# A change to a kernel

A Trainium2 kernel in Tile for eight cores. Each change is traced through the code before it is run; then its result is given, and at the end why.

## The inputs

From the reference program:

~~~python
kernel_name = 'mk_flamingo_gated_d1_seqx_r8_ee8ec2'
~~~

The reference program's inputs, by name, type and shape, before any split over the cores:

~~~text
x: bfloat16 [32, 128, 128]
ctx_1024: bfloat16 [32, 128, 128]
g_xattn: bfloat16 [1]
g_ffn: bfloat16 [1]
L0_xattn_Wqkv: bfloat16 [128, 384]
L0_xattn_bqkv: bfloat16 [384]
L0_xattn_Wqkv_aux: bfloat16 [128, 384]
L0_xattn_bqkv_aux: bfloat16 [384]
L0_xattn_Wo: bfloat16 [128, 128]
L0_xattn_bo: bfloat16 [128]
L0_xattn_g: bfloat16 [16]
L0_ffn_gate_w: bfloat16 [64, 128]
L0_ffn_gate_bias: bfloat16 [64]
L0_ffn_We_gate: bfloat16 [64, 128, 64]
L0_ffn_We_up: bfloat16 [64, 128, 64]
L0_ffn_We_down: bfloat16 [64, 64, 128]
L0_ffn_Ws_gate: bfloat16 [128, 64]
L0_ffn_Ws_up: bfloat16 [128, 64]
L0_ffn_Ws_down: bfloat16 [64, 128]
~~~

## The kernel

This version passes the check below.

~~~python
from contextlib import ExitStack, nullcontext
import concourse.bass as bass
import concourse.tile as tile
from concourse import mybir
from concourse.kernels.custom_comms.operand import get_peer_info
from concourse.libnrt import ArmIdentity
ACT = mybir.ActivationFunctionType
ALU = mybir.AluOpType
AX = mybir.AxisListType
ENG = mybir.EngineType
F32 = mybir.dt.float32
BF = mybir.dt.bfloat16
I32 = mybir.dt.int32
NB = 4
H = 16
DH = 8
D = 128
E = 64
NP = 32
NH = 2
HB = NB // NH
SCALE = 1.0 / (DH ** 0.5)
def input_shard_spec():
    c = ("core_a", "core_b", "hbm")
    return {"x": (c, None, None), "ctx_1024": (c, None, None)}
def _root_of(arm, n):
    want = arm.logical - arm.logical % 8
    base = int(arm) - int(arm) % 8
    for k in range(base, base + 8):
        a = ArmIdentity(k, n=n)
        if a.logical == want:
            return a
    raise AssertionError
def kernel(tc: tile.TileContext, ins: dict, outs: list) -> None:
    nc = tc.nc
    out = outs[0]
    ctx = ExitStack()
    with ctx:
        ctx.enter_context(nc.allow_low_precision(reason="bf16 operands"))
        cst = ctx.enter_context(tc.sbuf_pool(name="cst", bufs=1))
        wrk = ctx.enter_context(tc.sbuf_pool(name="wrk", bufs=2))
        moe = ctx.enter_context(tc.sbuf_pool(name="moe", bufs=6))
        hmp = ctx.enter_context(tc.sbuf_pool(name="hmp", bufs=14))
        dram = ctx.enter_context(tc.tile_pool(name="dram", bufs=1, space=bass.MemoryType.DRAM))
        pm = ctx.enter_context(tc.psum_pool(name="pm", bufs=2))
        cur = {}
        def open_pool(kind):
            if "cm" in cur:
                cur.pop("cm").__exit__(None, None, None)
            if kind:
                cur["n"] = cur.get("n", 0) + 1
                cur["cm"] = tc.psum_pool(name=f"pbig{cur['n']}", bufs=3 if kind == "att" else 6, reuse_waits="tile")
                cur["pool"] = cur["cm"].__enter__()
        open_pool("att")
        def big():
            return cur["pool"].tile([128, 2, 512], F32, name="big", tag="big")
        def bank():
            return cur["pool"].tile([128, 512], F32, name="bank", tag="bank")
        def misc(shape, dt=F32):
            return pm.tile(shape, dt, name="misc", tag="m")
        x_sb = cst.tile([128, NH, 2, D], BF, name="x_sb")
        c_sb = cst.tile([128, NH, 2, D], BF, name="c_sb")
        wq = cst.tile([128, 384], BF, name="wq")
        wa = cst.tile([128, 384], BF, name="wa")
        bcol = cst.tile([128, 2, 2], BF, name="bcol")
        bv = cst.tile([128, 2, D], BF, name="bv")
        bo = cst.tile([128, D], BF, name="bo")
        wo = cst.tile([128, D], BF, name="wo")
        gw = cst.tile([64, D], BF, name="gw")
        gb = cst.tile([128, E], BF, name="gb")
        gh = cst.tile([128, H], BF, name="gh")
        gx = cst.tile([128, 2], BF, name="gx")
        wg = cst.tile([128, E + 2, 64], BF, name="wg")
        wu = cst.tile([128, E + 2, 64], BF, name="wu")
        wd = cst.tile([128, NP + 1, D], BF, name="wd")
        def tok(ap):
            return ap.rearrange("b t d -> (b t) d").rearrange("(h p i) d -> p h (i d)", h=NH, i=2)
        def flat(t, h):
            return t[:, h].rearrange("p i d -> p (i d)")
        xin, cin = tok(ins["x"][:, :, :]), tok(ins["ctx_1024"][:, :, :])
        nc.sync.dma_start(out=flat(x_sb, 0), in_=xin[:, 0])
        nc.scalar.dma_start(out=c_sb[:].rearrange("p h i d -> p h (i d)"), in_=cin)
        nc.sync.dma_start(out=wq[:], in_=ins["L0_xattn_Wqkv"][:, :])
        nc.scalar.dma_start(out=wa[:], in_=ins["L0_xattn_Wqkv_aux"][:, :])
        for s, n in enumerate(("L0_xattn_bqkv", "L0_xattn_bqkv_aux")):
            nc.sync.dma_start(out=bcol[:, s, :], in_=ins[n][0:256].rearrange("(c p) -> p c", p=128))
        nc.sync.dma_start(out=gh[:], in_=ins["L0_xattn_g"][None, :].to_broadcast([128, H]))
        nc.sync.dma_start(out=flat(x_sb, 1), in_=xin[:, 1])
        nc.sync.dma_start(out=gx[:, 0:1], in_=ins["g_xattn"][None, :].to_broadcast([128, 1]))
        nc.sync.dma_start(out=gx[:, 1:2], in_=ins["g_ffn"][None, :].to_broadcast([128, 1]))
        for s, n in enumerate(("L0_xattn_bqkv", "L0_xattn_bqkv_aux")):
            nc.sync.dma_start(out=bv[:, s, :], in_=ins[n][256:384][None, :].to_broadcast([128, D]))
        nc.sync.dma_start(out=gw[:], in_=ins["L0_ffn_gate_w"][:, :])
        nc.sync.dma_start(out=bo[:], in_=ins["L0_xattn_bo"][None, :].to_broadcast([128, D]))
        nc.sync.dma_start(out=wo[:], in_=ins["L0_xattn_Wo"][:, :])
        nc.sync.dma_start(out=gb[:], in_=ins["L0_ffn_gate_bias"][None, :].to_broadcast([128, E]))
        nc.sync.dma_start(out=wg[:, E, :], in_=ins["L0_ffn_Ws_gate"][:, :])
        nc.sync.dma_start(out=wu[:, E, :], in_=ins["L0_ffn_Ws_up"][:, :])
        nc.sync.dma_start(out=wd[0:64, NP, :], in_=ins["L0_ffn_Ws_down"][:, :])
        for q in range(4):
            es = slice(q * 16, (q + 1) * 16)
            ps = slice(q * 8, (q + 1) * 8)
            nc.sync.dma_start(out=wg[:, es, :], in_=ins["L0_ffn_We_gate"][es, :, :].rearrange("e h f -> h e f"))
            nc.sync.dma_start(out=wu[:, es, :], in_=ins["L0_ffn_We_up"][es, :, :].rearrange("e h f -> h e f"))
            nc.sync.dma_start(out=wd[:, ps, :],
                              in_=ins["L0_ffn_We_down"][es, :, :].rearrange("(p two) f h -> (two f) p h", two=2))
        identb = cst.tile([128, 128], BF, name="identb")
        identf = cst.tile([128, 128], F32, name="identf")
        nc.vector.memset(identb[:], 0.0)
        mhalf = cst.tile([128, 2], F32, name="mhalf")
        nc.vector.memset(mhalf[:], -0.5)
        nc.gpsimd.affine_select(out=identb[:], in_=identb[:], compare_op=ALU.not_equal, fill=1.0, base=0,
                                pattern=[[-1, 128]], channel_multiplier=1)
        pidx = cst.tile([128, 1], I32, name="pidx")
        nc.gpsimd.iota(pidx[:], pattern=[[0, 1]], base=0, channel_multiplier=1)
        nc.gpsimd.memset(wg[:, E + 1, :], 0.0)
        nc.gpsimd.memset(wu[:, E + 1, :], 0.0)
        nc.gpsimd.memset(wd[64:128, NP, :], 0.0)
        jidx = cst.tile([128, 1], I32, name="jidx")
        jf = cst.tile([128, 1], F32, name="jf")
        jm = cst.tile([128, 4], BF, name="jm")
        warm = cst.tile([128, 1], F32, name="warm")
        nc.scalar.activation(warm[:], mhalf[:, 0:1], ACT.Exp)
        xnT = cst.tile([128, NB, 128], BF, name="xnT")
        cT = cst.tile([128, NB, 128], BF, name="cT")
        qbd = cst.tile([128, NB, 4, 128], BF, name="qbd")
        kT = cst.tile([128, 2, NB, 128], BF, name="kT")
        vau = cst.tile([128, 2, NB, H, DH + 1], BF, name="vau")
        xb = cst.tile([128, NH, 2, D], F32, name="xb")
        x1 = cst.tile([128, NH, 2, D], F32, name="x1")
        xhT = cst.tile([128, NH, 2, 128], BF, name="xhT")
        cwb = cst.tile([128, NH, NP, 256], BF, name="cwb")
        fin = cst.tile([128, NH, 2, D], BF, name="fin")
        every = cst.tile([128, 8, NH, 256], BF, name="every")
        for s in range(2):
            nc.vector.memset(vau[:, s, :, :, DH], 1.0)
        bcf = cst.tile([128, 2, 2], F32, name="bcf")
        gt = cst.tile([128, H], F32, name="gt")
        gate = cst.tile([128, 2, H], F32, name="gate")
        tg = cst.tile([128, 2], F32, name="tg")
        def ln_stats(src):
            st = wrk.tile([128, 2, 6], F32, name="st", tag="st")
            mv = wrk.tile([128, 2, 2], F32, name="mv", tag="mv")
            ve = wrk.tile([128, 2], F32, name="ve", tag="ve")
            rs = wrk.tile([128, 2], F32, name="rs", tag="rs")
            for i in range(2):
                nc.vector.bn_stats(st[:, i, :], src[:, i, :])
            for i in range(2):
                nc.vector.bn_aggr(mv[:, i, :], st[:, i, :])
            nc.vector.tensor_scalar(ve[:], mv[:, :, 1], 1e-5, None, op0=ALU.add)
            nc.gpsimd.tensor_tensor(rs[:], ve[:], mhalf[:], op=ALU.pow)
            return mv, rs
        def ln_apply(src, dst, mv, rs):
            for i in range(2):
                nc.vector.tensor_scalar(dst[:, i, :], src[:, i, :], mv[:, i, 0:1], rs[:, i:i + 1],
                                        op0=ALU.subtract, op1=ALU.mult)
        def t2(ap):
            return ap.rearrange("p (b t) -> p b t", b=HB)
        def evac_t(engine, dst, pt, h):
            o = dst[:, 2 * h:2 * h + 2, :].rearrange("d b (i p) -> d i b p", i=2)
            engine(o, pt[:].rearrange("d i (b p) -> d i b p", b=2))
        def transpose2(src, ident, dt):
            pt = misc([128, 2, 128], dt)
            for i in range(2):
                nc.tensor.transpose(pt[:, i, :], src[:, i, :], ident[:])
            return pt
        def project(src, w, h, with_q):
            bs = slice(2 * h, 2 * h + 2)
            ps = big()
            if with_q:
                nc.tensor.matmul(ps[:, 0, 0:256], lhsT=w[:, 0:128], rhs=src[:, bs, :], start=True, stop=True)
            nc.tensor.matmul(ps[:, 0, 256:512], lhsT=w[:, 128:256], rhs=src[:, bs, :], start=True, stop=True)
            for b in range(HB):
                nc.tensor.matmul(ps[:, 1, b * 128:(b + 1) * 128], lhsT=src[:, 2 * h + b, :], rhs=w[:, 256:384],
                                 start=True, stop=True)
            return ps
        def evac_v(k, h, ps):
            nc.vector.tensor_tensor(vau[:, k, 2 * h:2 * h + 2, :, 0:DH],
                                    ps[:, 1, 0:256].rearrange("p (b h d) -> p b h d", b=HB, h=H),
                                    gate[:, k, :].unsqueeze(1).unsqueeze(3).to_broadcast([128, HB, H, DH]), op=ALU.mult)
        def evac_k(k, h, ps, act):
            o, i = kT[:, k, 2 * h:2 * h + 2, :], t2(ps[:, 0, 256:512])
            if act:
                nc.scalar.activation(o, i, ACT.Identity, bias=bcf[:, k, 1:2])
            else:
                nc.vector.tensor_scalar(o, i, bcf[:, k, 1:2], None, op0=ALU.add)
        def evac_q(ps):
            qT = wrk.tile([128, 2, 128], BF, name="qT", tag="qT")
            nc.vector.tensor_scalar(qT[:], t2(ps[:, 0, 0:256]), bcf[:, 0, 0:1], None, op0=ALU.add)
            return qT
        def mask_q(b, qT):
            nc.vector.tensor_tensor(qbd[:, b], qT[:, b % 2].unsqueeze(1).to_broadcast([128, 4, 128]),
                                    jm[:].unsqueeze(2).to_broadcast([128, 4, 128]), op=ALU.mult)
        def project_second(mv, rs):
            xn = wrk.tile([128, 2, D], BF, name="xn", tag="xn")
            ln_apply(x_sb[:, 1], xn, mv, rs)
            yield from hold(3)
            pt = transpose2(xn, identb, BF)
            evac_t(nc.vector.tensor_copy, xnT, pt, 1)
            yield from hold(1)
            ps = project(xnT, wq, 1, True)
            qT = evac_q(ps)
            evac_k(0, 1, ps, False)
            evac_v(0, 1, ps)
            mask_q(2, qT)
            yield
            mask_q(3, qT)
        rcp = cst.tile([128, NB, 2 * H], F32, name="rcp")
        atT = {}
        units = [(b, k, c) for b in range(NB) for k in (1, 0) for c in range(2)]
        sps, es, ts, ots = {}, {}, {}, {}
        last_e = {}
        def scores(n):
            if n >= len(units):
                return
            b, k, c = units[n]
            sps[n] = big()
            for m in range(2):
                r = slice(32 * (2 * c + m), 32 * (2 * c + m) + 32)
                nc.tensor.matmul(sps[n][:, m, :], lhsT=kT[r, k, b, :], rhs=qbd[r, b, :, :], start=True, stop=True)
        def exps(n):
            last_e[0] = es[n] = moe.tile([128, 8, 128], BF, name="e", tag="e")
            nc.scalar.activation(es[n][:], sps.pop(n)[:].rearrange("p a n -> p (a n)"), ACT.Exp)
        def values(n):
            b, k, c = units[n]
            if b not in ots:
                ots[b] = misc([128, 2, H, DH + 1])
            o = ots[b]
            e = es.pop(n)
            for m in range(8):
                hd = 8 * c + m
                nc.tensor.matmul(o[:, k, hd, :], lhsT=e[:, m, :], rhs=vau[:, k, b, hd, :], start=True, stop=True)
            if n % 4 == 3:
                normalize(b, o)
        def normalize(b, o):
            ts[b] = wrk.tile([128, 2, H * DH], F32, name="t", tag="t")
            of = o[:].rearrange("p s h e -> p (s h) e")
            with tc.high_priority():
                nc.vector.reciprocal(rcp[:, b, :], of[:, :, DH])
                nc.vector.tensor_tensor(ts[b][:].rearrange("p s (h d) -> p (s h) d", d=DH), of[:, :, 0:DH],
                                        rcp[:, b, :].unsqueeze(2).to_broadcast([128, 2 * H, DH]), op=ALU.mult)
        def urgent(h):
            return nullcontext() if h == 0 else tc.high_priority(offset=250)
        def combine(b):
            h, k2 = divmod(b, HB)
            if k2 == 0:
                atT[h] = wrk.tile([128, 2, 128], BF, name="atT", tag="atT")
            t = ts.pop(b)
            at = wrk.tile([128, D], BF, name="at", tag="at")
            with urgent(h):
                nc.vector.tensor_tensor(at[:], t[:, 0], t[:, 1], op=ALU.add)
            yield from hold(2)
            pt = misc([128, 128], BF)
            with urgent(h):
                nc.tensor.transpose(pt[:], at[:], identb[:])
                nc.vector.tensor_copy(atT[h][:, :, k2 * 64:(k2 + 1) * 64], pt[:].rearrange("c (i p) -> c i p", i=2))
            yield from hold(1)
            if k2 == HB - 1:
                outproj(h)
                yield
                yield from route(h)
        flag = cst.tile([1, 1], I32, name="flag")
        def check_range():
            n = NB * 2 * H
            r = rcp[:].rearrange("p b h -> p (b h)")
            lo = wrk.tile([128, n], F32, name="lo", tag="lo")
            nc.vector.tensor_scalar(lo[:], r, 1e20, None, op0=ALU.is_le)
            ok = wrk.tile([128, n], F32, name="ok", tag="ok")
            cnt = wrk.tile([128, 1], F32, name="cnt", tag="cnt")
            nc.vector.scalar_tensor_tensor(ok[:], r, 1e-30, lo[:], op0=ALU.is_ge, op1=ALU.mult, accum_out=cnt[:])
            cb = wrk.tile([128, 2], BF, name="cb", tag="cb")
            nc.vector.tensor_copy(cb[:, 0:1], cnt[:])
            nc.vector.memset(cb[:, 1:2], 1.0)
            pt = misc([1, 1])
            nc.tensor.matmul(pt[:], lhsT=cb[:, 0:1], rhs=cb[:, 1:2], start=True, stop=True)
            nc.vector.tensor_copy(flag[:], pt[:])
        def safe_attention(b):
            o = misc([128, 2, H, DH + 1])
            for k in range(2):
                for i in range(4):
                    r = slice(32 * i, 32 * i + 32)
                    st = big()
                    for j in range(4):
                        nc.tensor.matmul(st[:, 0, j * 128:(j + 1) * 128], lhsT=qbd[r, b, j, :], rhs=kT[r, k, b, :],
                                         start=True, stop=True)
                    sv = st[:, 0, :].rearrange("p (j k) -> p j k", j=4)
                    mx = wrk.tile([128, 4], F32, name="mx", tag="mx")
                    nc.vector.tensor_reduce(mx[:], sv, op=ALU.max, axis=AX.X)
                    sh = wrk.tile([128, 4, 128], F32, name="sh", tag="sh")
                    nc.vector.tensor_tensor(sh[:], sv, mx[:].unsqueeze(2).to_broadcast([128, 4, 128]), op=ALU.subtract)
                    e = wrk.tile([128, 4, 128], BF, name="eq", tag="eq")
                    nc.scalar.activation(e[:], sh[:], ACT.Exp)
                    pt = misc([128, 4, 128], BF)
                    for j in range(4):
                        nc.tensor.transpose(pt[:, j, :], e[:, j, :], identb[:])
                    et = wrk.tile([128, 4, 128], BF, name="et", tag="et")
                    nc.vector.tensor_copy(et[:], pt[:])
                    for j in range(4):
                        nc.tensor.matmul(o[:, k, 4 * i + j, :], lhsT=et[:, j, :], rhs=vau[:, k, b, 4 * i + j, :],
                                         start=True, stop=True)
            normalize(b, o)
        def hold(k):
            for _ in range(k):
                yield
        def outproj(h):
            pw = misc([128, 2, D])
            with urgent(h):
                for i in range(2):
                    nc.tensor.matmul(pw[:, i, :], lhsT=atT[h][:, i, :], rhs=wo[:], start=True, stop=True)
                nc.vector.scalar_tensor_tensor(x1[:, h], pw[:], tg[:, 0:1], xb[:, h], op0=ALU.mult, op1=ALU.add)
        act_open = [False, False]
        nd = [0]
        routed = [False, False]
        def route(h):
            xf = wrk.tile([128, HB, D], F32, name="xf", tag="xf")
            with urgent(h):
                mv, rs = ln_stats(x1[:, h])
            yield
            with urgent(h):
                ln_apply(x1[:, h], xf, mv, rs)
            yield from hold(4)
            pt = misc([128, HB, 128])
            xl = wrk.tile([128, HB, 128], BF, name="xl", tag="xl")
            with urgent(h):
                for i in range(HB):
                    nc.tensor.transpose(pt[:, i, :], xf[:, i, :], identf[:])
                nc.vector.tensor_copy(xhT[:, h], pt[:])
                nc.vector.tensor_tensor(xl[:], pt[:], xhT[:, h], op=ALU.subtract)
            yield from hold(2)
            pl = misc([128, HB, E])
            with urgent(h):
                for i in range(HB):
                    nc.tensor.matmul(pl[:, i, :], lhsT=xhT[:, h, i, :], rhs=gwT[:], start=True, stop=False)
                    nc.tensor.matmul(pl[:, i, :], lhsT=xl[:, i, :], rhs=gwT[:], start=False, stop=True)
            sg = wrk.tile([128, HB, E], F32, name="sg", tag="sg")
            while not act_open[h]:
                yield
            th = wrk.tile([128, HB, E], F32, name="th", tag="th")
            nc.scalar.activation(th[:], pl[:], ACT.Tanh, scale=0.5)
            yield
            sc = wrk.tile([128, HB, E], F32, name="sc", tag="sc")
            gs = wrk.tile([128, HB, 8], F32, name="gs", tag="gs")
            g8 = wrk.tile([128, HB, 8, 8], F32, name="g8", tag="g8")
            t8 = wrk.tile([128, HB, 8], F32, name="t8", tag="t8")
            gm = wrk.tile([128, HB, 8], F32, name="gm", tag="gm")
            mk = wrk.tile([128, HB, E], F32, name="mk", tag="mk")
            m8 = wrk.tile([128, HB, 8], F32, name="m8", tag="m8")
            w = wrk.tile([128, HB, E], F32, name="w", tag="w")
            den = wrk.tile([128, HB], F32, name="den", tag="den")
            rd = wrk.tile([128, HB], F32, name="rd", tag="rd")
            wb = wrk.tile([128, HB, E], BF, name="wb", tag="wb")
            nc.gpsimd.tensor_scalar(sg[:], th[:], 0.5, 0.5, op0=ALU.mult, op1=ALU.add)
            two = range(HB)
            with (tc.high_priority() if h == 0 else urgent(h)):
                for i in two:
                    nc.vector.scalar_tensor_tensor(sc[:, i], th[:, i], 0.5, gbf[:], op0=ALU.mult, op1=ALU.add)
                for i in two:
                    for g in range(8):
                        nc.vector.max(g8[:, i, g, :], sc[:, i, g * 8:(g + 1) * 8])
                for i in two:
                    nc.vector.tensor_tensor(gs[:, i], g8[:, i, :, 0], g8[:, i, :, 1], op=ALU.add)
                for i in two:
                    nc.vector.max(t8[:, i], gs[:, i])
                for i in two:
                    nc.vector.tensor_tensor(gm[:, i], gs[:, i], t8[:, i, 3:4].to_broadcast([128, 8]), op=ALU.is_ge)
                for i in two:
                    nc.vector.tensor_scalar(gm[:, i], gm[:, i], 1e30, -1e30, op0=ALU.mult, op1=ALU.add)
                for i in two:
                    nc.vector.tensor_tensor(mk[:, i].rearrange("p (g e) -> p g e", g=8), sc[:, i].rearrange("p (g e) -> p g e", g=8),
                                            gm[:, i].unsqueeze(2).to_broadcast([128, 8, 8]), op=ALU.add)
                for i in two:
                    nc.vector.max(m8[:, i], mk[:, i])
                for i in two:
                    nc.vector.scalar_tensor_tensor(w[:, i], mk[:, i], m8[:, i, 7:8], sg[:, i],
                                                   op0=ALU.is_ge, op1=ALU.mult, accum_out=den[:, i:i + 1])
                for i in two:
                    nc.vector.tensor_scalar(rd[:, i:i + 1], den[:, i:i + 1], 1e-20, 0.4, op0=ALU.add, op1=ALU.mult)
                for i in two:
                    nc.vector.reciprocal(rd[:, i:i + 1], rd[:, i:i + 1])
                for i in two:
                    nc.vector.tensor_scalar(wb[:, i], w[:, i], rd[:, i:i + 1], None, op0=ALU.mult)
            yield from hold(5)
            pt = misc([64, HB, 128], BF)
            wT = wrk.tile([64, HB * 128], BF, name="wT", tag="wT")
            with urgent(h):
                for i in range(HB):
                    nc.tensor.transpose(pt[:, i, :], wb[:, i, :], identb[:])
                nc.vector.tensor_copy(wT[:], pt[:].rearrange("e b t -> e (b t)"))
            nd[0] += 1
            wdr = dram.tile([E, HB * 128], BF, name=f"wdr{nd[0]}")
            nc.sync.dma_start(out=wdr[:], in_=wT[:])
            for lo, hi in ((0, 2), (2, 8), (8, 18), (18, 32)):
                for two in range(2):
                    src = wdr[:].rearrange("(p two) t -> two p t", two=2)[two, lo:hi, :]
                    nc.sync.dma_start(out=cwb[two * 64:two * 64 + 64, h, lo:hi, :],
                                      in_=src.unsqueeze(0).to_broadcast([64, hi - lo, HB * 128]))
            routed[h] = True
        NG = NP // 2 + 1
        glist = [(h, g) for h in range(NH) for g in range(NG)]
        gus, ss, us, hms = {}, {}, {}, {}
        ybox = []
        def pairs_of(g):
            return (NP,) if g == 0 else (2 * g - 2, 2 * g - 1)
        def gate_up(n):
            if n >= len(glist):
                return
            h, g = glist[n]
            gus[n] = (bank(), bank())
            for t, w in ((0, wg), (1, wu)):
                for k, p in enumerate(pairs_of(g)):
                    nc.tensor.matmul(gus[n][t][:, k * 256:(k + 1) * 256],
                                     lhsT=w[:, 2 * p:2 * p + 2, :].rearrange("h e f -> h (e f)"),
                                     rhs=xhT[:, h], start=True, stop=True)
        def silu_mul(n, copy, pool=False):
            h, g = glist[n]
            w = 256 * len(pairs_of(g))
            gu = gus.pop(n)
            s = moe.tile([128, 512], BF, name="s", tag="s")
            nc.scalar.activation(s[:, 0:w], gu[0][:, 0:w], ACT.Silu)
            uin = gu[1][:, 0:w]
            if copy:
                uc = moe.tile([128, 512], BF, name="uc", tag="uc")
                nc.scalar.copy(uc[:, 0:w], uin)
                uin = uc[:, 0:w]
            us[n] = hmp.tile([128, 512], BF, name="u", tag="u")
            (nc.gpsimd if pool else nc.vector).tensor_tensor(us[n][:, 0:w], uin, s[:, 0:w], op=ALU.mult)
        def weigh(n, pool):
            h, g = glist[n]
            if g == 0:
                hms[n] = us.pop(n)
                return
            hms[n] = hmp.tile([128, 512], BF, name="hm", tag="hm")
            p = pairs_of(g)[0]
            eng = nc.gpsimd if pool else nc.vector
            eng.tensor_tensor(hms[n][:], us.pop(n)[:], cwb[:, h, p:p + 2, :].rearrange("p k t -> p (k t)"), op=ALU.mult)
        def down(n):
            h, g = glist[n]
            if not ybox:
                ybox.append(misc([128, NH, 2, D]))
            y = ybox[0]
            hm = hms.pop(n)
            prs = pairs_of(g)
            for k, p in enumerate(prs):
                for i in range(2):
                    nc.tensor.matmul(y[:, h, i, :], lhsT=hm[:, k * 256 + i * 128:k * 256 + (i + 1) * 128], rhs=wd[:, p, :],
                                     start=n == 0 and k == 0 and i == 0, stop=g == NG - 1 and k == 1, skip_group_check=True)
            if g == NG - 1:
                nc.vector.scalar_tensor_tensor(fin[:, h], y[:, h], tg[:, 1:2], x1[:, h], op0=ALU.mult, op1=ALU.add)
        gwT = cst.tile([128, E], BF, name="gwT")
        gbf = cst.tile([128, E], F32, name="gbf")
        def prepare():
            nc.gpsimd.tensor_copy(identf[:], identb[:])
            nc.gpsimd.tensor_scalar(gbf[:], gb[:], 0.5, None, op0=ALU.add)
            ptg = misc([128, E], BF)
            nc.tensor.transpose(ptg[:], gw[:], identb[0:64, 0:64])
            nc.vector.tensor_copy(gwT[:], ptg[:])
            bg = cst.tile([128, 2, D], F32, name="bg")
            for s in range(2):
                nc.gpsimd.tensor_tensor(bg[:, s, :].rearrange("p (h d) -> p h d", d=DH),
                                        bv[:, s, :].rearrange("p (h d) -> p h d", d=DH),
                                        gate[:, s, :].unsqueeze(2).to_broadcast([128, H, DH]), op=ALU.mult)
            yield
            bs = cst.tile([128, D], BF, name="bs")
            nc.gpsimd.tensor_tensor(bs[:], bg[:, 0], bg[:, 1], op=ALU.add)
            yield
            yield
            pt = misc([128, 128], BF)
            nc.tensor.transpose(pt[:], bs[:], identb[:])
            bT = cst.tile([128, 128], BF, name="bT")
            nc.vector.tensor_copy(bT[:], pt[:])
            yield
            pc = misc([128, D])
            nc.tensor.matmul(pc[:], lhsT=bT[:], rhs=wo[:], start=True, stop=True)
            crow = cst.tile([128, D], F32, name="crow")
            nc.vector.tensor_tensor(crow[:], pc[:], bo[:], op=ALU.add)
            nc.vector.tensor_scalar(crow[:], crow[:], tg[:, 0:1], None, op0=ALU.mult)
            for h in range(NH):
                nc.gpsimd.tensor_tensor(xb[:, h], x_sb[:, h], crow[:].unsqueeze(1).to_broadcast([128, 2, D]), op=ALU.add)
        n_arm = 128
        with tc.collective(replica_groups=[list(range(8))], shared_outs=[every[:]], sems=NH) as cc:
            def ship():
                ovs = [out[:, :, :].rearrange("(r b) t d -> r (b t) d", r=8)[:, h * 256:(h + 1) * 256, :]
                       .rearrange("r (p i) d -> p r (i d)", i=2) for h in range(NH)]
                for arm in tc.SwitchCoreId([ENG.Pool, ENG.SP], n=n_arm):
                    root = _root_of(arm, n_arm)
                    rank = arm.logical % 8
                    if rank:
                        pi = get_peer_info(arm.pa, root.pa)
                        for h in range(NH):
                            cc.remote_dma(every[:, rank, h, :], flat(fin, h), remote_sem=cc.sems[h],
                                          pid=pi.peer_pid, routing_id=pi.peer_routing_id, dma_engine_mask=pi.peer_dma_mask)
                    else:
                        total = 0
                        for k in range(int(arm) - int(arm) % 8, int(arm) - int(arm) % 8 + 8):
                            a = ArmIdentity(k, n=n_arm)
                            if k != int(arm):
                                total += bin(get_peer_info(a.pa, root.pa).peer_dma_mask).count("1")
                        cc.wait_entry_barrier(synchronizes=[every[:]])
                        for h in range(NH):
                            nc.sync.dma_start(out=ovs[h][:, 0], in_=flat(fin, h))
                            cc.wait_inc(cc.sems[h], total, acquire=[every[:, :, h, :]])
                            nc.sync.dma_start(out=ovs[h][:, 1:8], in_=every[:, 1:8, h, :])
            jobs = []
            def step():
                for j in list(jobs):
                    try:
                        next(j)
                    except StopIteration:
                        jobs.remove(j)
            with tc.manual_schedule(engines={ENG.Activation, ENG.DVE, ENG.Pool, ENG.PE}):
                l0 = ln_stats(x_sb[:, 0])
                nc.vector.tensor_scalar(jidx[:], pidx[:], 3, 3, op0=ALU.logical_shift_right, op1=ALU.bitwise_and)
                nc.vector.tensor_copy(jf[:], jidx[:])
                for j in range(4):
                    nc.vector.tensor_scalar(jm[:, j:j + 1], jf[:], float(j), SCALE, op0=ALU.is_equal, op1=ALU.mult)
                evac_t(nc.scalar.copy, cT, transpose2(c_sb[:, 0], identb, BF), 0)
                pc0 = project(cT, wa, 0, False)
                evac_t(nc.scalar.copy, cT, transpose2(c_sb[:, 1], identb, BF), 1)
                xn0 = wrk.tile([128, 2, D], BF, name="xn", tag="xn")
                ln_apply(x_sb[:, 0], xn0, *l0)
                nc.vector.tensor_copy(bcf[:], bcol[:])
                nc.scalar.activation(gt[:], gh[:], ACT.Tanh, scale=0.5)
                evac_k(1, 0, pc0, True)
                evac_t(nc.vector.tensor_copy, xnT, transpose2(xn0, identb, BF), 0)
                px = project(xnT, wq, 0, True)
                pc1 = project(cT, wa, 1, False)
                evac_k(1, 1, pc1, True)
                for k in range(2):
                    nc.vector.tensor_scalar(gate[:, k, :], gt[:], k - 0.5, 0.5, op0=ALU.mult, op1=ALU.add)
                evac_v(1, 0, pc0)
                qT0 = evac_q(px)
                evac_k(0, 0, px, True)
                nc.scalar.activation(tg[:], gx[:], ACT.Tanh)
                mask_q(0, qT0)
                scores(0)
                evac_v(0, 0, px)
                l1 = ln_stats(x_sb[:, 1])
                evac_v(1, 1, pc1)
                mask_q(1, qT0)
                scores(1)
            with tc.manual_schedule(engines={ENG.Activation}):
                jobs.append(project_second(*l1))
                for n in range(len(units)):
                    scores(n + 2)
                    exps(n)
                    step()
                    if n >= 1:
                        values(n - 1)
                    if n >= 4 and n % 4 == 0:
                        jobs.append(combine(n // 4 - 1))
                    if n == 3:
                        jobs.append(prepare())
                    step()
                values(len(units) - 1)
            open_pool("moe")
            with tc.manual_schedule(engines={ENG.Activation}):
                nc.scalar.activation(warm[:], last_e[0][:, 0, 0:1], ACT.Silu)
                act_open[0] = True
                jobs.append(combine(NB - 1))
                while not routed[0]:
                    step()
                gate_up(0)
                gate_up(1)
                CL, DL = 5, 7
                on_pool = (2, 4, 6, 8, 10, 12, 14, 16, 19, 21, 23, 25, 27, 29)
                mul_on_pool = (1, 2, 3, 5, 6, 7, 9)
                NT = len(glist)
                for n in range(NT + DL):
                    gate_up(n + 2)
                    if n == 20:
                        check_range()
                    if n == 8:
                        act_open[1] = True
                    if n < NT:
                        silu_mul(n, n in mul_on_pool or (n % 2 == 1 and n < NT - 2), n in mul_on_pool)
                    step()
                    if 0 <= n - CL < NT:
                        m = n - CL
                        weigh(m, m in on_pool)
                    if 0 <= n - DL < NT:
                        down(n - DL)
                    step()
                open_pool(None)
            nok = nc.values_load(flag[0:1, 0:1], engines=[ENG.PE, ENG.Activation, ENG.DVE, ENG.Pool, ENG.SP],
                                 min_val=0, max_val=NB * 2 * H * 128)
            with tc.If(nok < NB * 2 * H * 128, preferred_fallthrough_block=False):
                open_pool("att")
                for b in range(NB):
                    safe_attention(b)
                    for _ in combine(b):
                        pass
                open_pool("moe")
                ybox.clear()
                for n in range(len(glist)):
                    gate_up(n)
                    silu_mul(n, False)
                    weigh(n, False)
                    down(n)
                open_pool(None)
            ship()
~~~

## The check

Each version is built for the chip and then run in the instruction-level simulator with its race detector on. The run must end, and the outputs must be finite and agree with the reference within bounds. A version can fail by a data race, a semaphore race, a deadlock, NaN or inf, wrong values, a read of memory that it has not written, or a refusal by the build. The simulator fills memory that was never written with NaN and refuses most reads of bytes that still belong to an earlier tile. Tile gives a tile its slot at its first write; tiles of one tag take their slots in the order in which the code first writes them, while other ready work may be reordered; a deadlock over slots is found when the kernel is built. The race detector takes semaphore waits and drains, with what follows from them, as order. Queue order serves between TensorE's matmuls and transposes, except in the row-tile case below; on another engine it does not order a compute instruction's write after an earlier compute instruction's read, whatever the distance. It also counts as data races, when nothing orders them, two engines on one PSUM bank and 32-partition quadrant, reads included; two matmuls from different row tiles of one tiling mode into one bank and quadrant; and two Pool instructions in which different Q7 cores both read or both write the same 16 partitions, the cores being counted from each operand's start partition. A wait on an engine's compute instruction covers its earlier compute instructions. Most reads of SBUF or PSUM bytes last written under another tensor's name are refused, padding included.

## Change 1, to the kernel above

~~~diff
--- before.py
+++ after.py
@@ -42,7 +42,7 @@
         moe = ctx.enter_context(tc.sbuf_pool(name="moe", bufs=6))
         hmp = ctx.enter_context(tc.sbuf_pool(name="hmp", bufs=14))
         dram = ctx.enter_context(tc.tile_pool(name="dram", bufs=1, space=bass.MemoryType.DRAM))
-        pm = ctx.enter_context(tc.psum_pool(name="pm", bufs=2))
+        pm = ctx.enter_context(tc.psum_pool(name="pm", bufs=1))
         cur = {}
         def open_pool(kind):
             if "cm" in cur:
@@ -56,8 +56,8 @@
             return cur["pool"].tile([128, 2, 512], F32, name="big", tag="big")
         def bank():
             return cur["pool"].tile([128, 512], F32, name="bank", tag="bank")
-        def misc(shape, dt=F32):
-            return pm.tile(shape, dt, name="misc", tag="m")
+        def misc(shape, dt=F32, tag="m"):
+            return pm.tile(shape, dt, name="misc", tag=tag)
         x_sb = cst.tile([128, NH, 2, D], BF, name="x_sb")
         c_sb = cst.tile([128, NH, 2, D], BF, name="c_sb")
         wq = cst.tile([128, 384], BF, name="wq")
@@ -159,8 +159,8 @@
         def evac_t(engine, dst, pt, h):
             o = dst[:, 2 * h:2 * h + 2, :].rearrange("d b (i p) -> d i b p", i=2)
             engine(o, pt[:].rearrange("d i (b p) -> d i b p", b=2))
-        def transpose2(src, ident, dt):
-            pt = misc([128, 2, 128], dt)
+        def transpose2(src, ident, dt, tag="m"):
+            pt = misc([128, 2, 128], dt, tag)
             for i in range(2):
                 nc.tensor.transpose(pt[:, i, :], src[:, i, :], ident[:])
             return pt
@@ -224,7 +224,7 @@
         def values(n):
             b, k, c = units[n]
             if b not in ots:
-                ots[b] = misc([128, 2, H, DH + 1])
+                ots[b] = misc([128, 2, H, DH + 1], tag="o")
             o = ots[b]
             e = es.pop(n)
             for m in range(8):
@@ -436,7 +436,7 @@
         def down(n):
             h, g = glist[n]
             if not ybox:
-                ybox.append(misc([128, NH, 2, D]))
+                ybox.append(misc([128, NH, 2, D], tag="o"))
             y = ybox[0]
             hm = hms.pop(n)
             prs = pairs_of(g)
@@ -515,7 +515,7 @@
                     nc.vector.tensor_scalar(jm[:, j:j + 1], jf[:], float(j), SCALE, op0=ALU.is_equal, op1=ALU.mult)
                 evac_t(nc.scalar.copy, cT, transpose2(c_sb[:, 0], identb, BF), 0)
                 pc0 = project(cT, wa, 0, False)
-                evac_t(nc.scalar.copy, cT, transpose2(c_sb[:, 1], identb, BF), 1)
+                evac_t(nc.scalar.copy, cT, transpose2(c_sb[:, 1], identb, BF, "o"), 1)
                 xn0 = wrk.tile([128, 2, D], BF, name="xn", tag="xn")
                 ln_apply(x_sb[:, 0], xn0, *l0)
                 nc.vector.tensor_copy(bcf[:], bcol[:])
@@ -548,7 +548,7 @@
                         values(n - 1)
                     if n >= 4 and n % 4 == 0:
                         jobs.append(combine(n // 4 - 1))
-                    if n == 3:
+                    if n == 1:
                         jobs.append(prepare())
                     step()
                 values(len(units) - 1)
~~~

### Trace

1. The diff, hunk by hunk.
 - Pool `pm` goes from `bufs=2` to `bufs=1`, in PSUM.
 - `misc` gains a `tag` argument with default `"m"`, so `pm` may hold several tags with one slot each.
 - `transpose2` passes a tag through, default `"m"`.
 - `values` allocates `ots[b]`, [128, 2, 16, 9] F32, under `"o"`.
 - `down` allocates `ybox`, [128, 2, 2, 128] F32, under `"o"`.
 - The transpose of `c_sb[:, 1]` uses `"o"`.
 - `prepare()` is queued at `n == 1` instead of `n == 3`.

2. PSUM space. `ots` takes 288 × 4 = 1152 bytes and `ybox` 512 × 4 = 2048 bytes, one bank each. The largest `"m"` tiles (`pt` of [128, 2, 128] F32 and `pw`) take 1024 bytes. `pm` is therefore one bank for `m` and one for `o`, two as before. The `att` pool holds 3 `big` tiles of two banks and the `moe` pool 6 `bank` tiles. The total is 8 banks in either phase, which fits exactly.

3. First block, where PE, DVE, Pool and ACT follow code order. The `m` tiles are the transpose of `c_sb[:, 0]`, then that of `xn0`. The first is read by `evac_t(nc.scalar.copy, cT, ...)`, written well before the second, so the slot comes free. The `o` tile is the transpose of `c_sb[:, 1]`, read by its own `evac_t` before `ots[0]` is written. No cycle forms here.

4. Second block, by hand, two `step()` calls per n (a, b). `project_second` yields at 0a, 0b and 1a, and at 1b it writes its `m` transpose and evacuates it. `prepare` now first runs at 1b, behind it in `jobs`: `ptg` is written and copied to `gwT`. At 2a it makes `bs`, at 2b it yields, at 3a it uses `pt`, at 3b `pc`, and then `xb` is written. Each `m` tile has its reader in code before the next one is written.

5. Does the earlier `prepare` read anything unwritten? It reads `gate` (written in the first block), `tg` (same), `gb`, `gw`, `bv`, `bo` and `wo` (loaded by DMA at the top), plus `identb` and `x_sb`. All are written earlier in the code under those names, and Tile derives the waits. `xb` is needed by `outproj(0)`, which comes later still.

6. Attention jobs. `combine(0)` is queued at n = 4 and uses `m` at 5b. `combine(1)` uses `m` at 9b, `outproj(0)` at 10a, and `route(0)` transposes at 13a. `combine(2)`, queued at n = 12, uses `m` at 13b. `route(0)` writes `pl` at 14a and then waits for `act_open[0]`. Is another `m` tile written while `pl` is held? From 14a to 15b there is none, since `combine(2)` ends at 14a. `pl` is read by `ACT.Tanh` at the first step of the third block, before `combine(3)` reaches its transpose. That suspicion closes.

7. `o` during attention. `values` writes `ots[b]` at units 4b to 4b+3, and `if n % 4 == 3: normalize(b, o)` reads it before `ots[b+1]` is written. `normalize` goes to `ts`, which has two slots, and `combine(b)` consumes it. This closes.

8. Third block. `while not routed[0]: step()` runs seven steps. `combine(3)` uses `m` at step 3, `outproj(1)` at step 4, and `route(0)` writes its `wb` transpose at step 7. `route(1)` has only reached its second hold by then. In the main loop `route(1)` writes `pt` at 1a and `pl` at 2a. `pl` is held until `act_open[1]` at n = 8, and Tanh follows at 8a. No other `m` tile is written from 2a to 8a. The next are the `wb` transpose at 11a and `check_range` at n = 20.

9. `ybox` is first written in `down(0)` at n = 7, after `normalize(3)` has read `ots[3]`. It stays live to the last `down`, and `check_range` takes `m`, so nothing requests `o` meanwhile. Its only `start=True` matmul is still at n == 0, and the bank is its own.

10. The `tc.If` block is built whether or not the branch is taken. `safe_attention(b)` begins with `o = misc([128, 2, H, DH + 1])`. The diff did not touch that call, so it takes the default tag `"m"`. The loop has `pt = misc([128, 4, 128], BF)`, also `"m"`. Can both live in one slot?

11. Run b = 0, k = 0, i = 0. The `tile()` call gives `o` no slot. `pt` is first written by the four transposes and takes the only `m` slot. `nc.vector.tensor_copy(et[:], pt[:])` is its last read, so it is released. The matmuls `nc.tensor.matmul(o[:, k, 4 * i + j, :], lhsT=et...` then make the first write of `o`, which takes the slot.

12. i = 1. A new `pt` is to be written by `nc.tensor.transpose(pt[:, j, :], e[:, j, :], identb[:])` and needs the `m` slot. That slot belongs to `o` until its last accessor, `normalize(b, o)`, placed after both loops. `normalize` reads all of `o`, including columns written from the `et` of i = 1. That `et` is copied from the `pt` that cannot get a slot. The chain is: `pt` waits for the release of `o`; that waits for `normalize`; that for the i = 1 matmuls; those for `et`; that for `pt`.

13. Can reordering avoid it? All the edges are data dependencies apart from the slot wait. The first writes of tag `m` come in code order, and `o` precedes the second `pt`. Even if `o` took its slot first of all, the first `pt` would be stuck the same way. With `bufs=2` the second slot served `pt` beside `o`; one slot cannot.

14. The rest of that branch is benign: `combine(b)` runs to its end with act_open already True, so `pl` is read at once, and `down` uses `"o"`, free after the first `ybox`. These do not relieve step 12.

15. Weighing. The main path's `m` and `o` sequences hold together, the closest place being `pl` at 14a just behind `combine(2)` at 13b. The fallback path needs two live `m` tiles with a single slot, on every schedule. The cycle should be met when the kernel is built, before any simulation. The forecast is a slot deadlock in `safe_attention`.

Verdict before the run: it deadlocks (chance of passing: 3 in 100).

### Result

The version deadlocked.

~~~text
concourse.bass_interp.DeadlockException: Deadlock detected!
Tile misc_1397 (needed by I-1398, InstMatmult from kernel.py::295) is waiting for a slot of tag 'm' of pool 'pm' (bufs=1); all of that tag's slots are held by misc_1363.
Tile eq_1439 (needed by I-1440, InstActivation from kernel.py::292) is waiting for a slot of tag 'eq' (without tag= or offset=, a tile's tag is its name) of pool 'wrk' (bufs=2); all of that tag's slots are held by eq_1395, eq_1417.
Tile sh_1481 (needed by I-1482, InstTensorTensor from kernel.py::290) is waiting for a slot of tag 'sh' (without tag= or offset=, a tile's tag is its name) of pool 'wrk' (bufs=2); all of that tag's slots are held by sh_1437, sh_1459.
Tile big_1550 (needed by I-1551, InstMatmult from kernel.py::284) is waiting for a slot of tag 'big' (without tag= or offset=, a tile's tag is its name) of pool 'pbig3' (bufs=3); all of that tag's slots are held by big_1474, big_1496, big_1518.
Tile mx_1523 (needed by I-1524, InstTensorReduce from kernel.py::288) is waiting for a slot of tag 'mx' (without tag= or offset=, a tile's tag is its name) of pool 'wrk' (bufs=2); all of that tag's slots are held by mx_1479, mx_1501.
If the tiles on a line above must be live at the same time, raise bufs= for their tag or give some of them another tag.
Core 0, ins I-1399, InstMatmult from kernel.py::295 deadlocked waiting for instruction I-1398, InstMatmult from kernel.py::295 to start in instruction I-1399
Core 0, ins I-1400, InstMatmult from kernel.py::295 deadlocked waiting for instruction I-1398, InstMatmult from kernel.py::295 to start in instruction I-1400
Core 0, ins I-1403, InstTensorCopy from kernel.py::297 deadlocked waiting for instruction I-1398, InstMatmult from kernel.py::295 to complete in instruction I-1403
Core 0, ins I-1403, InstTensorCopy from kernel.py::297 deadlocked waiting for instruction I-1400, InstMatmult from kernel.py::295 to complete in instruction I-1403
[cut]
~~~

## Trying a fix

Step 12 found this fault: `misc_1397` is the second `pt` (i = 1), transposed at line 295, and `misc_1363` is `o`, which holds the only `m` slot of `pm`. A repair can give `o` another slot; tag `o` already exists for exactly such accumulating tiles.

~~~diff
--- before.py
+++ after.py
@@ -276,5 +276,5 @@
             nc.vector.tensor_copy(flag[:], pt[:])
         def safe_attention(b):
-            o = misc([128, 2, H, DH + 1])
+            o = misc([128, 2, H, DH + 1], tag="o")
             for k in range(2):
                 for i in range(4):
~~~

With `o` under its own tag, each `pt` needs the `m` slot only until its copy to `et`. The `o` slot passes from the first `ybox` to the four attention outputs, each ended by `normalize`, and then to the second `ybox`. PSUM stays at 2 + 6 = 8 banks. The remaining risk is a second fault hidden behind the build error, for example in the earlier `prepare()`; steps 4 to 9 give no sign of one. Chance of passing: 92 in 100.

The patched version passed the check.

The run confirms that the build completes and the check passes with `o` under tag `"o"`, though not on a chip. It does not show that the `tc.If` branch was executed, nor does it prove the moved `prepare()` alone. The patch cures the fault and keeps every hunk of the change. "exactly such accumulating tiles" is false: the attention matmuls all have `start=True, stop=True`, and the tag also carries the transpose of `c_sb[:, 1]`.

## Why change 1 failed

The deciding rule comes from the message and the statement of the check: a tag has `bufs` slots, and all tiles that must be live together have to fit in them. In the passing kernel the second slot of `"m"` carried `pt` beside `o`. The change gave `values` and `down` the new tag but left the call in `safe_attention` on the default.

On a chip. The build stops while the instructions are being ordered, so no program exists and nothing reaches a chip.

The trace in hindsight. Steps 10 to 13 decided it, and they hold. One statement in step 2 is false: the largest `"m"` tile is not 1024 bytes, because the `o` of `safe_attention` is also an `"m"` tile in the failing version and takes 1152 bytes. It still fits one bank, so the count of eight banks stands. The "second hold" of step 8 holds only as the second yield of `hold(4)`, which is the first hold in `route`; the second one, `hold(2)`, comes after `pt` is written at 1a. The patched version differs only in the tag of `o`, and its pass supports what the trace says of the main path: the moved `prepare()`, `pl` held from 14a, the `"o"` tiles and the eight banks pass together. The `tc.If` branch builds there too; whether it was executed is not shown.

To carry over. When a pool's tag is split or its `bufs` lowered, list every caller of the allocating helper, including those in a rarely taken `tc.If` branch. For each tag, count the tiles that must be live at once, such as one live across a loop and one allocated inside it, and check that `bufs` covers them; if not, raise `bufs` or give one of them another tag.
